# A change to a kernel

A Trainium2 kernel in Tile for eight cores. Each change is traced through the code before it is run; then its result is given, and at the end why.

## The inputs

From the reference program:

~~~python
kernel_name = 'mk_cond_resid_d2_seqx_r2_08221c'
~~~

The reference program's inputs, by name, type and shape, before any split over the cores:

~~~text
x: bfloat16 [4, 1024, 1024]
cond_2048: bfloat16 [4, 1024]
L0_cond_W_emb: bfloat16 [1024, 2048]
L0_cond_b_emb: bfloat16 [2048]
L0_cond_g_norm: bfloat16 [1024]
L0_cond_W_qkv: bfloat16 [1024, 3072]
L0_cond_g_q: bfloat16 [64]
L0_cond_g_k: bfloat16 [64]
L0_cond_W_out: bfloat16 [1024, 1024]
L1_cond_b: bfloat16 [1024]
~~~

## The kernel

This version passes the check below.

~~~python
import concourse.bass as bass
import concourse.tile as tile
from concourse import mybir
from concourse.libnrt import PhysicalAddress, get_dma_mask_from_physical, logical_to_physical_core_id
from concourse.masks import make_identity
BF = mybir.dt.bfloat16
F32 = mybir.dt.float32
A = mybir.AluOpType
AF = mybir.ActivationFunctionType
POOL = mybir.EngineType.Pool
SP = mybir.EngineType.SP
ALL = ("core_a", "core_b", "hbm")
PAIR = ("core_a", "core_b")
def input_shard_spec():
    return {
        "x": (PAIR, None, None),
        "L0_cond_W_emb": (None, ALL),
        "L0_cond_W_out": (None, "hbm"),
        "L1_cond_b": ("hbm",),
    }
LIMIT = 72.0
def _target(arm, r):
    base = arm.logical - arm.logical % 8
    phys = logical_to_physical_core_id(base + r, arm.node_id_4)
    pa = PhysicalAddress.from_phys(phys, node_id=arm.node_id_4)
    return pa, get_dma_mask_from_physical(arm.pa.phys, phys)
def kernel(tc, ins, outs):
    nc = tc.nc
    x, cond = ins["x"], ins["cond_2048"]
    We, be = ins["L0_cond_W_emb"], ins["L0_cond_b_emb"]
    gn, Wqkv = ins["L0_cond_g_norm"], ins["L0_cond_W_qkv"]
    gq, gk = ins["L0_cond_g_q"], ins["L0_cond_g_k"]
    Wo, b1 = ins["L0_cond_W_out"], ins["L1_cond_b"]
    out = outs[0]
    pieces = [(0, 2), (256, 2), (512, 2), (768, 1), (896, 1)]
    gath0 = nc.dram_tensor("gath0", [128, 7, 2, 512], BF, kind="Internal")
    qb = [(0, 256), (256, 256), (512, 256), (768, 128), (896, 128)]
    sq_blk = [(0, 512), (512, 256), (768, 128), (896, 128)]
    trips = [(0, 0, 4), (1, 0, 4), (2, 0, 4), (3, 0, 4), (4, 0, 3), (4, 3, 4)]
    pid = nc.partition_id()
    half = pid & 1
    ENG = mybir.EngineType
    with (
        tc.sbuf_pool(name="sb", bufs=1) as sb,
        tc.sbuf_pool(name="wk", bufs=2) as wk,
        tc.sbuf_pool(name="pt", bufs=3) as pt,
        tc.psum_pool(name="psS", bufs=2) as psS,
        tc.psum_pool(name="psA", bufs=4) as psA,
        tc.manual_schedule(engines={ENG.PE, ENG.Activation, ENG.DVE, ENG.Pool, ENG.SP}),
    ):
        ident = sb.tile([128, 128], BF, name="ident")
        rows = [sb.tile([128, 128], BF, name=f"rows{i}") for i in range(2)]
        We_s = wk.tile([128, 8, 256], BF, name="We_s", tag="We", bufs=1)
        xt = [sb.tile([128, 1024], BF, name=f"xt{i}") for i in range(8)]
        Wall = wk.tile([128, 6, 8, 256], BF, name="Wall", tag="W", bufs=1)
        W_s = [[Wall[:, 2 * i + j] for j in range(2)] for i in range(2)]
        Wv = Wall[:, 4:6].rearrange("p a k c -> p (a k c)").rearrange("p (k c) -> p k c", k=8)
        Wo_s = [sb.tile([128, 4, 512], BF, name=f"Wo{i}") for i in range(2)]
        b1_s = sb.tile([128, 512], BF, name="b1_s")
        oTall = sb.tile([128, 8, 4, 128], BF, name="oT")
        oT = [oTall[:, q0 // 128 : (q0 + n) // 128] for q0, n in qb]
        peer = [
            sb.tile([128, qb[b][1] // 128, p1 - p0, 128], BF, name=f"peer{i}") for i, (b, p0, p1) in enumerate(trips)
        ]
        ssr = sb.tile([128, 8, 2], F32, name="ssr")
        ost = [None, None] + [sb.tile([128, n, 512], BF, name=f"ost{i + 2}") for i, (_, n) in enumerate(pieces[2:])]
        for t in rows:
            nc.vector.memset(t[:], 0.0)
        nc.scalar.dma_start(out=rows[0][0:32, :], in_=cond[:, :].rearrange("b (k c) -> (b k) c", c=128))
        nc.scalar.preload_act_table_set("natural_log_exp_and_others")
        nc.sync.dma_start(out=We_s[:], in_=We[:, :].rearrange("(k p) c -> p k c", p=128))
        nc.scalar.dma_start(out=rows[1][0:16, :], in_=be[:].rearrange("(r c) -> r c", c=128))
        nc.scalar.dma_start(out=rows[1][16:24, :], in_=gn[:].rearrange("(r c) -> r c", c=128))
        for w, g in enumerate((gq, gk)):
            nc.scalar.dma_start(
                out=rows[1][24 + w : 25 + w, :].rearrange("a (d c) -> a d c", d=2),
                in_=g[:].rearrange("(a d c) -> a d c", a=1, d=1).broadcast_to([1, 2, 64]),
            )
        xr = x[0, :, :].rearrange("(n p) d -> p n d", p=128)
        Wr = Wqkv[:, :].rearrange("(k p) c -> p k c", p=128)
        for i in range(4):
            nc.sync.dma_start(out=xt[i][:], in_=xr[:, i, :])
        for w in (1, 0):
            nc.sync.dma_start(out=W_s[w][0][:], in_=Wr[:, :, bass.ds(half * 512 + 1024 * w, 256)])
        for i in range(4, 8):
            nc.sync.dma_start(out=xt[i][:], in_=xr[:, i, :])
        nc.sync.dma_start(out=Wv[:], in_=Wr[:, :, bass.ds(half * 512 + 2048, 512)])
        for w in range(2):
            nc.sync.dma_start(out=W_s[w][1][:], in_=Wr[:, :, bass.ds(half * 512 + 1024 * w + 256, 256)])
        nc.sync.dma_start(
            out=Wo_s[0][:], in_=Wo[bass.ds(half * 512, 512), :].rearrange("(k p) c -> p k c", p=128)
        )
        nc.sync.dma_start(
            out=Wo_s[1][:], in_=Wo[bass.ds(512 - half * 512, 512), :].rearrange("(k p) c -> p k c", p=128)
        )
        nc.sync.dma_start(out=b1_s[:], in_=b1[:].rearrange("(a c) -> a c", a=1).broadcast_to([128, 512]))
        make_identity(nc, ident[:])
        e6 = sb.tile([128, 1], F32, name="e6")
        nc.vector.memset(e6[:], 1e-6)
        with tc.collective(
            replica_groups=[list(range(8))],
            shared_outs=[ssr[:]],
            sems=1,
        ) as cc:
            cps = psA.tile([128, 128], BF, name="cps", tag="acc")
            nc.tensor.transpose(cps[:], rows[0][:], ident[:])
            condT = sb.tile([128, 8, 4], BF, name="condT")
            nc.vector.tensor_copy(condT[:], cps[:, 0:32].rearrange("p (b k) -> p k b", b=4))
            eps = psA.tile([128, 2, 4], F32, name="eps", tag="acc")
            for c in range(2):
                for k in range(8):
                    nc.tensor.matmul(
                        eps[:, c, :],
                        We_s[:, k, 128 * c : 128 * c + 128],
                        condT[:, k, :],
                        start=(k == 0),
                        stop=(k == 7),
                    )
            ssm = sb.tile([128, 2, 4, 2], F32, name="ssm")
            nc.vector.tensor_copy(ssm[:], eps[:].unsqueeze(3).broadcast_to([128, 2, 4, 2]))
            inc = cc.remote_dma_broadcast_einops(
                ssr[:],
                ssm[:].rearrange("p c b d -> p c (b d)"),
                remote_sem=cc.sems[0],
                rearrange="R p c S -> S p R c",
            )
            cc.wait_inc(cc.sems[0], inc, acquire=[ssr[:]])
            vps = psA.tile([128, 128], BF, name="vps", tag="acc")
            nc.tensor.transpose(vps[:], rows[1][:], ident[:])
            vec = sb.tile([128, 26], F32, name="vec")
            ssx = sb.tile([128, 8], F32, name="ssx")
            rx = sb.tile([128, 8], F32, name="rx")
            xnT = wk.tile([128, 8, 1024], BF, name="xnT", tag="xnT", bufs=1)
            dg = {}
            KO = (4, 5, 6, 7, 0, 1, 2, 3)
            def x_stats(i):
                scr = wk.tile([128, 1024], BF, name="scr", tag=f"scr{i % 2}", bufs=1)
                if i % 2 == 0:
                    nc.scalar.activation(scr[:], xt[i][:], AF.Square, accum_out=ssx[:, i : i + 1])
                else:
                    nc.vector.scalar_tensor_tensor(
                        scr[:], xt[i][:], 1.0, xt[i][:], A.mult, A.mult, accum_out=ssx[:, i : i + 1]
                    )
            def x_rms(i, n=1):
                sl = slice(i, i + n)
                nc.scalar.activation(rx[:, sl], ssx[:, sl], AF.Ln, scale=1.0 / 1024, bias=e6[:])
                nc.scalar.activation(rx[:, sl], rx[:, sl], AF.Exp, scale=-0.5)
                for j in range(i, i + n):
                    dg[j] = wk.tile([128, 128], BF, name=f"dg{j}", tag="dg", bufs=4)
                    r1 = rx[:, j : j + 1]
                    if j == 1:
                        nc.scalar.activation(dg[j][:], ident[:], AF.Identity, scale=r1)
                    else:
                        nc.vector.tensor_scalar(dg[j][:], ident[:], r1, None, A.mult)
            def x_tr(ps, i, db):
                c = 128 * (i % 4)
                nc.tensor.matmul(
                    ps[:, c : c + 128], xt[i][:, 128 * db : 128 * db + 128], dg[i][:], start=True, stop=True
                )
            def x_mod(ps, th, db):
                dst = xnT[:, db, 512 * th : 512 * th + 512]
                if db in (0, 1, 4, 6):
                    nc.vector.tensor_scalar(
                        dst, ps, s1[:, db : db + 1], ssb[:, 8 + db : 9 + db], A.mult, A.add
                    )
                else:
                    nc.scalar.activation(
                        dst, ps, AF.Identity, scale=s1[:, db : db + 1], bias=ssb[:, 8 + db : 9 + db]
                    )
            def x_banks(n):
                big = [psS.tile([128, 2, 512], F32, name="psxx", tag="S") for _ in range(2)]
                return [big[i // 2][:, i % 2, :] for i in range(4)] + [
                    psA.tile([128, 512], F32, name="psx", tag="acc")[:] for _ in range(n)
                ]
            x_stats(0)
            x_stats(1)
            nc.vector.tensor_copy(vec[:], vps[:, 0:26])
            x_rms(0)
            x_stats(2)
            x_stats(3)
            for i in range(1, 4):
                x_rms(i)
            ssb = sb.tile([128, 16], F32, name="ssb")
            nc.vector.tensor_tensor(ssb[:], ssr[:].rearrange("p r c -> p (r c)"), vec[:, 0:16], A.add)
            s1 = sb.tile([128, 8], F32, name="s1")
            nc.vector.scalar_tensor_tensor(s1[:], ssb[:, 0:8], 1.0, vec[:, 16:24], A.add, A.mult)
            psx = x_banks(4)
            for i in range(4):
                for db in KO:
                    x_tr(psx[db], i, db)
            for db in KO:
                x_mod(psx[db], 0, db)
            msk = sb.tile([128, 4], BF, name="msk")
            gg = sb.tile([128, 1], F32, name="gg")
            g8 = sb.tile([128, 1], F32, name="g8")
            nc.gpsimd.tensor_tensor(gg[:], vec[:, 24:25], vec[:, 25:26], A.mult)
            nc.gpsimd.tensor_scalar(g8[:], gg[:], 0.125, None, A.mult)
            nc.gpsimd.tensor_tensor(gg[:], gg[:], gg[:], A.mult)
            nc.gpsimd.memset(msk[:], 0.0)
            for hh in range(2):
                sl = slice(64 * hh, 64 * hh + 64)
                nc.gpsimd.memset(msk[sl, hh : hh + 1], 1.0)
                nc.gpsimd.tensor_copy(msk[sl, 2 + hh : 3 + hh], gg[sl, :])
            V = sb.tile([128, 8, 8, 65], BF, name="V")
            nc.gpsimd.memset(V[:, :, :, 64:65], 1.0)
            xpT = sb.tile([128, 4, 1027], BF, name="xpT")
            nc.gpsimd.memset(xpT[:, :, 0:3], 0.0)
            dgc = sb.tile([128, 4, 4, 128], BF, name="dgc")
            wc = sb.tile([128, 4, 4], F32, name="wc")
            nc.gpsimd.tensor_copy(wc[:], condT[:, bass.ds((nc.gpsimd.partition_id() & 1) * 4, 4), :])
            nc.gpsimd.tensor_scalar(wc[:, :, 3:4], wc[:, :, 3:4], 1.0, None, A.add)
            def add_o(m):
                blk = Wo_s[0][:, m, 128 * m : 128 * m + 128]
                nc.gpsimd.tensor_tensor(blk, blk, ident[:], A.add)
            def taps(m):
                for j in range(4):
                    nc.gpsimd.tensor_scalar(dgc[:, m, j, :], ident[:], wc[:, m, j : j + 1], None, A.mult)
            qT = [sb.tile([128, 1024], BF, name=f"qT{p}") for p in range(4)]
            kT = [sb.tile([128, 1024], BF, name=f"kT{p}") for p in range(4)]
            rq = sb.tile([128, 2, 4, 4, 2], BF, name="rq")
            G = sb.tile([128, 2, 4, 4, 2], F32, name="G")
            raw, sq, rb = {}, {}, {}
            def U(p, w, th, late=False):
                ps = psA.tile([128, 512], F32, name="psq", tag="acc")
                for i, k in enumerate(KO):
                    nc.tensor.matmul(
                        ps[:],
                        W_s[w][p // 2][:, k, 128 * (p % 2) : 128 * (p % 2) + 128],
                        xnT[:, k, 512 * th : 512 * th + 512],
                        start=(i == 0),
                        stop=(i == 7),
                    )
                def evac():
                    sq[p, w, th] = wk.tile([128, 512], BF, name="sq", tag="sq", bufs=5)
                    raw[p, w, th] = wk.tile([128, 512], BF, name="raw", tag="raw", bufs=6)
                    nc.scalar.activation(sq[p, w, th][:], ps[:], AF.Square)
                    nc.vector.tensor_copy(raw[p, w, th][:], ps[:])
                if late:
                    return evac
                evac()
            def N1(p, w, th):
                n = 2 if w else 4
                ssq = psA.tile([128, 4, n], F32, name="ssq", tag="acc")
                for i in range(4):
                    nc.tensor.matmul(
                        ssq[:, i, :], sq[p, w, th][:, 128 * i : 128 * i + 128], msk[:, 0:n], start=True, stop=True
                    )
                ln = wk.tile([128, 4, 2], F32, name="ln", tag="ln")
                nc.scalar.activation(ln[:], ssq[:, :, 0:2], AF.Ln, scale=1.0 / 64, bias=e6[:])
                if w:
                    r = wk.tile([128, 4, 2], BF, name="r", tag="r")[:]
                else:
                    r = rq[:, th, p, :, :]
                nc.scalar.activation(r, ln[:], AF.Exp, scale=-0.5)
                if not w:
                    nc.vector.tensor_copy(G[:, th, p, :, :], ssq[:, :, 2:4])
                rb[p, w, th] = wk.tile([128, 4, 2, 64], BF, name="rb", tag="rb", bufs=4)
                nc.gpsimd.tensor_copy(rb[p, w, th][:], r.unsqueeze(3).broadcast_to([128, 4, 2, 64]))
            def N2(p, w, th):
                R = psA.tile([128, 512], F32, name="R", tag="acc")
                for i in range(4):
                    nc.tensor.matmul(
                        R[:, 128 * i : 128 * i + 128], rb[p, w, th][:, i, :, :], ident[:], start=True, stop=True
                    )
                sl = slice(512 * th, 512 * th + 512)
                if w:
                    nc.vector.tensor_tensor(kT[p][:, sl], raw[p, w, th][:], R[:], A.mult)
                else:
                    nc.vector.scalar_tensor_tensor(qT[p][:, sl], raw[p, w, th][:], g8[:], R[:], A.mult, A.mult)
            def VU(t):
                ps = psA.tile([128, 512], F32, name="psv", tag="acc")
                for k in range(8):
                    nc.tensor.matmul(
                        ps[:],
                        xnT[:, k, 128 * t : 128 * t + 128],
                        Wv[:, k, :],
                        start=(k == 0),
                        stop=(k == 7),
                    )
                nc.vector.tensor_copy(V[:, t, :, 0:64], ps[:].rearrange("p (h d) -> p h d", h=8))
            PT = {}
            def S(p, s, kts):
                q0, n = sq_blk[s]
                if (p, s) not in PT:
                    g = {512: 1, 256: 2, 128: 4}[n]
                    t = pt.tile([128, g, 8, 2, n], BF, name="PT", tag="PT")
                    for a in range(g):
                        PT[p + a, s] = t[:, a]
                g = 512 // n
                for k0 in kts[::g]:
                    ps = psS.tile([128, 2, g, n], F32, name="S", tag="S")
                    for j in range(g):
                        for hh in range(2):
                            sl = slice(64 * hh, 64 * hh + 64)
                            nc.tensor.matmul(
                                ps[:, hh, j, :],
                                kT[p][sl, 128 * (k0 + j) : 128 * (k0 + j) + 128],
                                qT[p][sl, q0 : q0 + n],
                                start=True,
                                stop=True,
                            )
                    nc.scalar.activation(
                        PT[p, s][:, k0 : k0 + g, :, :].rearrange("p j h q -> p h j q"), ps[:], AF.Exp
                    )
            def SH(p, b):
                S(p, 0, (2 * b, 2 * b + 1))
            def SQ(p, s, b):
                S(p, s, tuple(range(4 * b, 4 * b + 4)))
            o_t = {}
            def PV(p, b):
                q0, n = qb[b]
                s = max(i for i, (r, _) in enumerate(sq_blk) if r <= q0)
                c0, n = q0 - sq_blk[s][0], n // 128
                o = o_t[p, b] = wk.tile([128, 2, 128], BF, name="o", tag="o", bufs=4)
                ps = psA.tile([128, 2, 2, 65], F32, name="pso", tag="acc")
                for hh in range(2):
                    for a in range(n):
                        for kt in range(8):
                            nc.tensor.matmul(
                                ps[:, hh, a, :],
                                PT[p, s][:, kt, hh, c0 + 128 * a : c0 + 128 * a + 128],
                                V[:, kt, 2 * p + hh, :],
                                start=(kt == 0),
                                stop=(kt == 7),
                            )
                rc = wk.tile([128, 2, 2, 1], F32, name="rc", tag="rc")
                nc.vector.reciprocal(rc[:, :, 0:n, :], ps[:, :, 0:n, 64:65])
                nc.vector.tensor_tensor(
                    o[:, 0:n, :].rearrange("p a (h d) -> p h a d", h=2),
                    ps[:, :, 0:n, 0:64],
                    rc[:, :, 0:n, :].broadcast_to([128, 2, n, 64]),
                    A.mult,
                )
            def OT(p, b):
                n = qb[b][1]
                tp = psA.tile([128, 256], BF, name="tp", tag="acc")
                for a in range(n // 128):
                    nc.tensor.transpose(tp[:, 128 * a : 128 * a + 128], o_t[p, b][:, a, :], ident[:])
                dst, src = oT[b][:, :, p, :], tp[:, 0:n].rearrange("p (a q) -> p a q", q=128)
                if guarded:
                    return nc.vector.copy_predicated(dst, keep[:, 0 : n // 128, :], src)
                return nc.vector.tensor_copy(dst, src)
            ones = sb.tile([128, 1], BF, name="ones")
            nc.gpsimd.memset(ones[:], 1.0)
            keep = sb.tile([128, 2, 128], mybir.dt.uint8, name="keep")
            nc.gpsimd.memset(keep[:], 1)
            nsafe = sb.tile([1, 1], mybir.dt.int32, name="nsafe")
            guarded = []
            okt = []
            def bound():
                b2 = wk.tile([128, 64], F32, name="b2", tag="cvacc", bufs=3)
                ok = wk.tile([128, 64], BF, name="ok", tag="ok", bufs=1)
                r2 = rq[:].rearrange("p t a i h -> p (t a i h)")
                nc.vector.tensor_tensor(b2[:], r2, r2, A.mult)
                nc.vector.tensor_tensor(b2[:], b2[:], G[:].rearrange("p t a i h -> p (t a i h)"), A.mult)
                nc.vector.tensor_scalar(ok[:], b2[:], LIMIT * LIMIT, None, A.is_le)
                okt.append(ok)
            def count():
                ps = psA.tile([1, 64], F32, name="nok", tag="acc")
                nc.tensor.matmul(ps[:], ones[:], okt[0][:], start=True, stop=True)
                nf = wk.tile([1, 1], F32, name="nf", tag="nf", bufs=1)
                nc.vector.reduce_sum(nf[:], ps[:], axis=mybir.AxisListType.X)
                nc.vector.tensor_copy(nsafe[:], nf[:])
            def slow():
                safe = nc.values_load(
                    nsafe[0:1, 0:1],
                    engines=[ENG.PE, ENG.Activation, ENG.DVE, ENG.Pool, ENG.SP],
                    skip_runtime_bounds_check_because="a count, only compared",
                )
                guarded.append(1)
                with tc.If(safe < 8192):
                    nc.vector.memset(keep[:], 0)
                    with tc.For_i(0, 8, 1) as i:
                        for p in range(4):
                            slow_tile(i, p)
            def slow_tile(i, p):
                osl = wk.tile([128, 4, 2, 64], BF, name="osl", tag="rb", bufs=4)
                qs = wk.tile([128, 512], BF, name="qs", tag="raw", bufs=6)
                nc.scalar.copy(qs[:, 0:128], qT[p][:, bass.ds(i * 128, 128)])
                for hh in range(2):
                    sl = slice(64 * hh, 64 * hh + 64)
                    mx = wk.tile([128, 3], F32, name="mx", tag="mx", bufs=1)
                    pss = []
                    for j in range(2):
                        ps = psA.tile([128, 512], F32, name="Ss", tag="acc")
                        nc.tensor.matmul(
                            ps[:], qs[sl, 0:128], kT[p][sl, 512 * j : 512 * j + 512], start=True, stop=True
                        )
                        nc.vector.reduce_max(mx[:, j : j + 1], ps[:], axis=mybir.AxisListType.X)
                        pss.append(ps)
                    nc.vector.tensor_reduce(mx[:, 2:3], mx[:, 0:2], axis=mybir.AxisListType.X, op=A.max, negate=True)
                    et = []
                    for j in range(2):
                        tp = psA.tile([128, 4, 128], BF, name="tp", tag="acc")
                        e = wk.tile([128, 512], BF, name="e", tag="raw", bufs=6)
                        nc.scalar.activation(e[:], pss[j][:], AF.Exp, bias=mx[:, 2:3])
                        for k in range(4):
                            nc.tensor.transpose(tp[:, k, :], e[:, 128 * k : 128 * k + 128], ident[:])
                        et.append(wk.tile([128, 4, 128], BF, name="et", tag="sq", bufs=5))
                        nc.vector.tensor_copy(et[j][:], tp[:])
                    op = psA.tile([128, 2, 2, 65], F32, name="pso", tag="acc")
                    for kt in range(8):
                        nc.tensor.matmul(
                            op[:, 0, 0, :], et[kt // 4][:, kt % 4, :], V[:, kt, 2 * p + hh, :], start=(kt == 0), stop=(kt == 7)
                        )
                    nc.vector.reciprocal(mx[:, 0:1], op[:, 0, 0, 64:65])
                    nc.vector.tensor_scalar(osl[:, 0, hh, :], op[:, 0, 0, 0:64], mx[:, 0:1], None, A.mult)
                tp = psA.tile([128, 256], BF, name="tp", tag="acc")
                nc.tensor.transpose(tp[:, 0:128], osl[:, 0, :, :].rearrange("p h d -> p (h d)"), ident[:])
                nc.vector.tensor_copy(oTall[:, bass.ds(i, 1), p, :], tp[:, 0:128].unsqueeze(1))
            def send_o(i):
                b, p0, p1 = trips[i]
                for arm in tc.SwitchCoreId([POOL], n=128):
                    pa, mask = _target(arm, (arm.logical % 8) ^ 1)
                    cc.remote_dma(
                        peer[i][:],
                        oT[b][:, :, p0:p1, :],
                        remote_sem=cc.sems[i],
                        pid=pa.pnc,
                        routing_id=pa.rid,
                        dma_engine_mask=mask,
                    )
                    cc.wait_inc(cc.sems[i], bin(mask).count("1"), acquire=[peer[i][:]])
            ops = {}
            pe_half = nc.tensor.partition_id() & 1
            def OPa(b, m, np=4):
                t0, n = qb[b]
                ps = ops[b, m] = psA.tile([128, 512], F32, name="psu", tag="acc")
                ms = slice(128 * m, 128 * m + 128)
                for p in range(np):
                    nc.tensor.matmul(ps[:, 0:n], Wo_s[0][:, p, ms], oT[b][:, :, p, :], start=(p == 0), stop=False)
                for i in range(n // 128):
                    nc.tensor.matmul(
                        ps[:, 128 * i : 128 * i + 128],
                        xt[t0 // 128 + i][:, bass.ds(pe_half * 512 + 128 * m, 128)],
                        ident[:],
                        start=False,
                        stop=False,
                    )
            def OPb(i, m):
                b, p0, p1 = trips[i]
                t0, n = qb[b]
                ps = ops[b, m]
                ms = slice(128 * m, 128 * m + 128)
                for p in range(p0, p1):
                    nc.tensor.matmul(ps[:, 0:n], Wo_s[1][:, p, ms], peer[i][:, :, p - p0, :], start=False, stop=(p == 3))
                if p1 == 4:
                    if b < 2 or (b > 2 and m % 2):
                        nc.scalar.copy(xpT[:, m, 3 + t0 : 3 + t0 + n], ps[:, 0:n])
                    else:
                        nc.vector.tensor_copy(xpT[:, m, 3 + t0 : 3 + t0 + n], ps[:, 0:n])
            def OPc(b, m):
                n = qb[b][1]
                nc.tensor.matmul(
                    ops[b, m][:, 0:n], Wo_s[0][:, 3, 128 * m : 128 * m + 128], oT[b][:, :, 3, :], start=False, stop=False
                )
            def OP(b, m):
                OPa(b, m)
                OPb(b, m)
            def CV(t):
                for pc, (r0, n) in enumerate(pieces):
                    if r0 <= 128 * t < r0 + 128 * n:
                        break
                i = t - r0 // 128
                ps = psA.tile([128, 512], F32, name="psc", tag="acc")
                t0 = 128 * t
                for m in range(4):
                    for j in range(4):
                        nc.tensor.matmul(
                            ps[:, 128 * m : 128 * m + 128],
                            xpT[:, m, t0 + j : t0 + j + 128],
                            dgc[:, m, j, :],
                            start=(j == 0),
                            stop=(j == 3),
                        )
                nc.vector.tensor_tensor(ost[pc][:, i, :], ps[:], b1_s[:], A.add)
            cva = {}
            ost01 = wk.tile([128, 2, 2, 512], BF, name="ost01", tag="We", bufs=1)
            ost[0:2] = ost01[:, 0], ost01[:, 1]
            pend = []
            def CVA(pc, m):
                t0 = pieces[pc][0]
                if m == 0:
                    cva[pc] = wk.tile([128, 4, 256], BF, name="cvy", tag=f"scr{pc % 2}", bufs=1)
                acc = wk.tile([128, 256], F32, name="cvacc", tag="cvacc", bufs=3)
                nc.scalar.activation(acc[:], xpT[:, m, t0 : t0 + 256], AF.Identity, scale=wc[:, m, 0:1])
                pend.append((pc, m, acc))
            def CVD():
                while pend:
                    pc, m, acc = pend.pop(0)
                    t0 = pieces[pc][0]
                    for j in range(1, 4):
                        dst = cva[pc][:, m, :] if j == 3 else acc[:]
                        nc.vector.scalar_tensor_tensor(
                            dst, xpT[:, m, t0 + j : t0 + j + 256], wc[:, m, j : j + 1], acc[:], A.mult, A.add
                        )
            def CVT(pc):
                for i in range(2):
                    ps = psA.tile([128, 512], BF, name="psc", tag="acc")
                    for m in range(4):
                        nc.tensor.transpose(
                            ps[:, 128 * m : 128 * m + 128], cva[pc][:, m, 128 * i : 128 * i + 128], ident[:]
                        )
                    nc.vector.tensor_tensor(ost[pc][:, i, :], ps[:], b1_s[:], A.add)
            def OV(b, m):
                OP(b, m)
                CVD()
                CVA(b, m)
            def send_out(pc):
                sem = cc.sems[6 + pc]
                for arm in tc.SwitchCoreId([POOL], n=128):
                    r = arm.logical % 8
                    if r:
                        pa, mask = _target(arm, 0)
                        cc.remote_dma(
                            gath[pc][:, r - 1, :, :],
                            ost[pc][:],
                            remote_sem=sem,
                            pid=pa.pnc,
                            routing_id=pa.rid,
                            dma_engine_mask=mask,
                        )
                    else:
                        tot = sum(
                            bin(get_dma_mask_from_physical(_target(arm, k)[0].phys, arm.pa.phys)).count("1")
                            for k in range(1, 8)
                        )
                        cc.wait_inc(sem, tot, acquire=[gath[pc]])
            def copy_out(pc, ks, after=None):
                r0, n = pieces[pc]
                orows = out[:, r0 : r0 + 128 * n, :].rearrange("b (i p) (h c) -> b h p i c", p=128, h=2)
                for arm in tc.SwitchCoreId([SP], n=128):
                    if arm.logical % 8:
                        continue
                    first = None
                    if ks == "rest":
                        first = nc.sync.dma_start(
                            out=out[1:4, r0 : r0 + 128, :].rearrange("b p (h c) -> p b h c", h=2),
                            in_=gath[pc][:, 1:7, 0, :].rearrange("p (b h) c -> p b h c", h=2),
                        )
                    else:
                        for k in ks:
                            one = nc.sync.dma_start(
                                out=orows[k // 2, k % 2], in_=gath[pc][:, k - 1, :, :] if k else ost[pc][:]
                            )
                            first = first or one
                    if after is not None:
                        tc.add_manual_dep(
                            first.ins,
                            after.ins.name,
                            mybir.DependencyInfo(mybir.DependencyClass.Sync, mybir.DependencyReason.DATA),
                            reason="the o exchange goes first",
                        )
            e1 = U(0, 1, 0, True)
            e2 = U(0, 0, 0, True)
            e3 = U(1, 1, 0, True)
            for i in range(4, 8):
                x_stats(i)
            x_rms(4, 4)
            e1()
            psx = x_banks(0)
            for db in range(4):
                for i in range(4, 8):
                    x_tr(psx[db], i, db)
            e2()
            e3()
            N1(0, 1, 0)
            N1(0, 0, 0)
            for db in range(4):
                x_mod(psx[db], 1, db)
            def x_late(db):
                ps = psA.tile([128, 512], F32, name="psx", tag="acc")
                for i in range(4, 8):
                    x_tr(ps, i, db)
                x_mod(ps[:], 1, db)
            U(1, 0, 0)
            x_late(4); x_late(5)
            N2(0, 1, 0)
            VU(0)
            N2(0, 0, 0)
            x_late(6); x_late(7)
            VU(1)
            SH(0, 0); U(0, 1, 1); N1(1, 1, 0); N1(1, 0, 0)
            SH(0, 1); U(1, 1, 1); N1(0, 1, 1); VU(2); N2(0, 1, 1); VU(3); N2(1, 1, 0)
            SH(0, 2); VU(4); N1(1, 1, 1); N2(1, 0, 0)
            SH(0, 3); VU(5); N2(1, 1, 1)
            SH(1, 0); VU(6); U(2, 1, 0)
            SH(1, 1); VU(7); N1(2, 1, 0)
            SH(1, 2); U(2, 0, 0); N2(2, 1, 0)
            SH(1, 3); N1(2, 0, 0); U(2, 1, 1); N2(2, 0, 0); PV(0, 0)
            SH(2, 0); N1(2, 1, 1); U(3, 1, 0); N2(2, 1, 1)
            SH(2, 1); PV(0, 1); U(3, 0, 0); N1(3, 1, 0)
            SH(2, 2); U(3, 1, 1); N2(3, 1, 0); N1(3, 0, 0); OT(0, 0)
            SH(2, 3); N1(3, 1, 1); PV(1, 0); N2(3, 0, 0); OT(0, 1); U(0, 0, 1)
            SH(3, 0); PV(1, 1); N1(0, 0, 1); N2(3, 1, 1); OT(1, 0); U(1, 0, 1)
            for m in range(4):
                add_o(m)
            SH(3, 1); N2(0, 0, 1); U(2, 0, 1); N1(1, 0, 1); OT(1, 1)
            SH(3, 2); N1(2, 0, 1); PV(2, 0); N2(1, 0, 1); U(3, 0, 1); N2(2, 0, 1)
            SH(3, 3); N1(3, 0, 1); PV(2, 1); OT(2, 0)
            bound()
        g1 = wk.tile([128, 8, 2, 512], BF, name="g1", tag="xnT", bufs=1)
        gw = wk.tile([128, 24, 512], BF, name="gw", tag="W", bufs=1)
        g4 = sb.tile([128, 7, 1, 512], BF, name="g4")
        gath = [
            gath0[:, :, :, :],
            g1[:, 0:7],
            gw[:, 0:14].rearrange("p (k n) c -> p k n c", n=2),
            gw[:, 14:21].rearrange("p (k n) c -> p k n c", n=1),
            g4[:],
        ]
        with tc.collective(
            replica_groups=[list(range(8))], shared_outs=[*[t[:] for t in peer], *gath], sems=11
        ) as cc:
            SQ(0, 1, 0); PV(3, 0); OT(2, 1); N2(3, 0, 1)
            count()
            SQ(0, 1, 1); OT(3, 0); PV(3, 1)
            slow()
            SQ(1, 1, 0); OT(3, 1)
            send_o(0)
            send_o(1)
            PV(0, 2)
            SQ(1, 1, 1); OT(0, 2); OV(0, 0)
            taps(0)
            SQ(2, 1, 0); PV(1, 2); OV(0, 1); OT(1, 2)
            taps(1)
            SQ(2, 1, 1); OV(0, 2); OV(0, 3)
            taps(2)
            SQ(3, 1, 0); PV(2, 2); OV(1, 0); OT(2, 2)
            taps(3)
            SQ(3, 1, 1); OV(1, 1); CVT(0)
            send_out(0)
            copy_out(0, range(8))
            OV(1, 2)
            SQ(0, 2, 0); SQ(0, 2, 1); PV(3, 2); OV(1, 3); OT(3, 2)
            send_o(2)
            SQ(1, 2, 0); SQ(1, 2, 1); CVD(); PV(0, 3)
            SQ(2, 2, 0); SQ(2, 2, 1); PV(1, 3); OT(0, 3); CVT(1)
            send_out(1)
            copy_out(1, range(8))
            SQ(3, 2, 0); SQ(3, 2, 1); OV(2, 0); OT(1, 3); PV(2, 3)
            SQ(0, 3, 0); SQ(0, 3, 1); OV(2, 1); OT(2, 3); PV(3, 3)
            SQ(1, 3, 0); SQ(1, 3, 1); OV(2, 2); OT(3, 3)
            send_o(3)
            PV(0, 4)
            SQ(2, 3, 0); SQ(2, 3, 1); OV(2, 3); CVD(); OT(0, 4); PV(1, 4)
            SQ(3, 3, 0); SQ(3, 3, 1); OP(3, 0); OP(3, 1); CVT(2)
            send_out(2)
            OT(1, 4); PV(2, 4); OP(3, 2); OP(3, 3); OT(2, 4)
            send_o(4)
            PV(3, 4); CV(6)
            last = OT(3, 4)
            send_o(5)
            send_out(3)
            copy_out(2, range(8), last)
            copy_out(3, (0, 1))
            copy_out(3, "rest")
            for m in range(4):
                OPa(4, m, 3)
            for m in range(4):
                OPc(4, m)
                OPb(4, m)
            for m in range(4):
                OPb(5, m)
            CV(7)
            send_out(4)
            copy_out(4, (0, 1))
            copy_out(4, "rest")
~~~

## The check

Each version is built for the chip and then run in the instruction-level simulator with its race detector on. The run must end, and the outputs must be finite and agree with the reference within bounds. A version can fail by a data race, a semaphore race, a deadlock, NaN or inf, wrong values, a read of memory that it has not written, or a refusal by the build. The simulator fills memory that was never written with NaN and refuses most reads of bytes that still belong to an earlier tile. Tile gives a tile its slot at its first write; tiles of one tag take their slots in the order in which the code first writes them, while other ready work may be reordered; a deadlock over slots is found when the kernel is built.

## Change 1, to the kernel above

~~~diff
--- before.py
+++ after.py
@@ -95,8 +95,6 @@
         )
         nc.sync.dma_start(out=b1_s[:], in_=b1[:].rearrange("(a c) -> a c", a=1).broadcast_to([128, 512]))
         make_identity(nc, ident[:])
-        e6 = sb.tile([128, 1], F32, name="e6")
-        nc.vector.memset(e6[:], 1e-6)
         with tc.collective(
             replica_groups=[list(range(8))],
             shared_outs=[ssr[:]],
@@ -128,7 +126,7 @@
             vps = psA.tile([128, 128], BF, name="vps", tag="acc")
             nc.tensor.transpose(vps[:], rows[1][:], ident[:])
             vec = sb.tile([128, 26], F32, name="vec")
-            ssx = sb.tile([128, 8], F32, name="ssx")
+            ssx = sb.tile([128, 16], F32, name="ssx")
             rx = sb.tile([128, 8], F32, name="rx")
             xnT = wk.tile([128, 8, 1024], BF, name="xnT", tag="xnT", bufs=1)
             dg = {}
@@ -136,22 +134,27 @@
             def x_stats(i):
                 scr = wk.tile([128, 1024], BF, name="scr", tag=f"scr{i % 2}", bufs=1)
                 if i % 2 == 0:
-                    nc.scalar.activation(scr[:], xt[i][:], AF.Square, accum_out=ssx[:, i : i + 1])
+                    nc.scalar.activation(scr[:], xt[i][:], AF.Square, scale=1.0 / 32, accum_out=ssx[:, i : i + 1])
                 else:
                     nc.vector.scalar_tensor_tensor(
-                        scr[:], xt[i][:], 1.0, xt[i][:], A.mult, A.mult, accum_out=ssx[:, i : i + 1]
-                    )
-            def x_rms(i, n=1):
-                sl = slice(i, i + n)
-                nc.scalar.activation(rx[:, sl], ssx[:, sl], AF.Ln, scale=1.0 / 1024, bias=e6[:])
-                nc.scalar.activation(rx[:, sl], rx[:, sl], AF.Exp, scale=-0.5)
-                for j in range(i, i + n):
-                    dg[j] = wk.tile([128, 128], BF, name=f"dg{j}", tag="dg", bufs=4)
-                    r1 = rx[:, j : j + 1]
-                    if j == 1:
-                        nc.scalar.activation(dg[j][:], ident[:], AF.Identity, scale=r1)
-                    else:
-                        nc.vector.tensor_scalar(dg[j][:], ident[:], r1, None, A.mult)
+                        scr[:], xt[i][:], 1.0 / 1024, xt[i][:], A.mult, A.mult, accum_out=ssx[:, i : i + 1]
+                    )
+            def x_diag(i):
+                dg[i] = wk.tile([128, 128], BF, name=f"dg{i}", tag="dg", bufs=4)
+                nc.gpsimd.tensor_scalar(dg[i][:], ident[:], rx[:, i : i + 1], None, A.mult)
+            def x_head(i):
+                scr = wk.tile([128, 2, 512], BF, name="scr", tag=f"scr{i % 2}", bufs=1)
+                nc.scalar.activation(
+                    scr[:, 0, :], xt[i][:, 0:512], AF.Square, scale=1.0 / 32, accum_out=ssx[:, i : i + 1]
+                )
+                nc.vector.scalar_tensor_tensor(
+                    scr[:, 1, :], xt[i][:, 512:1024], 1.0 / 1024, xt[i][:, 512:1024], A.mult, A.mult,
+                    accum_out=ssx[:, 8 + i : 9 + i],
+                )
+                c = slice(i, i + 1)
+                nc.vector.scalar_tensor_tensor(rx[:, c], ssx[:, c], 1e-6, ssx[:, 8 + i : 9 + i], A.add, A.add)
+                nc.gpsimd.tensor_scalar(rx[:, c], rx[:, c], -0.5, None, A.pow)
+                x_diag(i)
             def x_tr(ps, i, db):
                 c = 128 * (i % 4)
                 nc.tensor.matmul(
@@ -172,14 +175,10 @@
                 return [big[i // 2][:, i % 2, :] for i in range(4)] + [
                     psA.tile([128, 512], F32, name="psx", tag="acc")[:] for _ in range(n)
                 ]
-            x_stats(0)
-            x_stats(1)
+            x_head(0)
             nc.vector.tensor_copy(vec[:], vps[:, 0:26])
-            x_rms(0)
-            x_stats(2)
-            x_stats(3)
             for i in range(1, 4):
-                x_rms(i)
+                x_head(i)
             ssb = sb.tile([128, 16], F32, name="ssb")
             nc.vector.tensor_tensor(ssb[:], ssr[:].rearrange("p r c -> p (r c)"), vec[:, 0:16], A.add)
             s1 = sb.tile([128, 8], F32, name="s1")
@@ -199,7 +198,7 @@
             nc.gpsimd.memset(msk[:], 0.0)
             for hh in range(2):
                 sl = slice(64 * hh, 64 * hh + 64)
-                nc.gpsimd.memset(msk[sl, hh : hh + 1], 1.0)
+                nc.gpsimd.memset(msk[sl, hh : hh + 1], 1.0 / 64)
                 nc.gpsimd.tensor_copy(msk[sl, 2 + hh : 3 + hh], gg[sl, :])
             V = sb.tile([128, 8, 8, 65], BF, name="V")
             nc.gpsimd.memset(V[:, :, :, 64:65], 1.0)
@@ -245,13 +244,13 @@
                     nc.tensor.matmul(
                         ssq[:, i, :], sq[p, w, th][:, 128 * i : 128 * i + 128], msk[:, 0:n], start=True, stop=True
                     )
-                ln = wk.tile([128, 4, 2], F32, name="ln", tag="ln")
-                nc.scalar.activation(ln[:], ssq[:, :, 0:2], AF.Ln, scale=1.0 / 64, bias=e6[:])
                 if w:
                     r = wk.tile([128, 4, 2], BF, name="r", tag="r")[:]
                 else:
                     r = rq[:, th, p, :, :]
-                nc.scalar.activation(r, ln[:], AF.Exp, scale=-0.5)
+                ms = wk.tile([128, 4, 2], F32, name="ms", tag="ln")
+                nc.vector.tensor_copy(ms[:], ssq[:, :, 0:2])
+                nc.gpsimd.tensor_scalar(r, ms[:], 1e-6, -0.5, A.add, A.pow)
                 if not w:
                     nc.vector.tensor_copy(G[:, th, p, :, :], ssq[:, :, 2:4])
                 rb[p, w, th] = wk.tile([128, 4, 2, 64], BF, name="rb", tag="rb", bufs=4)
@@ -412,6 +411,8 @@
                 b, p0, p1 = trips[i]
                 for arm in tc.SwitchCoreId([POOL], n=128):
                     pa, mask = _target(arm, (arm.logical % 8) ^ 1)
+                    if mask != _target(arm, 0)[1]:
+                        mask &= ~_target(arm, 0)[1]
                     cc.remote_dma(
                         peer[i][:],
                         oT[b][:, :, p0:p1, :],
@@ -457,14 +458,14 @@
             def OP(b, m):
                 OPa(b, m)
                 OPb(b, m)
-            def CV(t):
+            def CV(t, m0=0, m1=4):
                 for pc, (r0, n) in enumerate(pieces):
                     if r0 <= 128 * t < r0 + 128 * n:
                         break
                 i = t - r0 // 128
                 ps = psA.tile([128, 512], F32, name="psc", tag="acc")
                 t0 = 128 * t
-                for m in range(4):
+                for m in range(m0, m1):
                     for j in range(4):
                         nc.tensor.matmul(
                             ps[:, 128 * m : 128 * m + 128],
@@ -473,7 +474,8 @@
                             start=(j == 0),
                             stop=(j == 3),
                         )
-                nc.vector.tensor_tensor(ost[pc][:, i, :], ps[:], b1_s[:], A.add)
+                cs = slice(128 * m0, 128 * m1)
+                nc.vector.tensor_tensor(ost[pc][:, i, cs], ps[:, cs], b1_s[:, cs], A.add)
             cva = {}
             ost01 = wk.tile([128, 2, 2, 512], BF, name="ost01", tag="We", bufs=1)
             ost[0:2] = ost01[:, 0], ost01[:, 1]
@@ -506,15 +508,15 @@
                 OP(b, m)
                 CVD()
                 CVA(b, m)
-            def send_out(pc):
-                sem = cc.sems[6 + pc]
+            def send_out(pc, c0=0, c1=512):
+                sem = cc.sems[6 + pc + (c0 > 0)]
                 for arm in tc.SwitchCoreId([POOL], n=128):
                     r = arm.logical % 8
                     if r:
                         pa, mask = _target(arm, 0)
                         cc.remote_dma(
-                            gath[pc][:, r - 1, :, :],
-                            ost[pc][:],
+                            gath[pc][:, r - 1, :, c0:c1],
+                            ost[pc][:, :, c0:c1],
                             remote_sem=sem,
                             pid=pa.pnc,
                             routing_id=pa.rid,
@@ -525,23 +527,26 @@
                             bin(get_dma_mask_from_physical(_target(arm, k)[0].phys, arm.pa.phys)).count("1")
                             for k in range(1, 8)
                         )
-                        cc.wait_inc(sem, tot, acquire=[gath[pc]])
-            def copy_out(pc, ks, after=None):
+                        cc.wait_inc(sem, tot, acquire=[gath[pc][:, :, :, c0:c1]])
+            def copy_out(pc, ks, after=None, c0=0, c1=512):
                 r0, n = pieces[pc]
-                orows = out[:, r0 : r0 + 128 * n, :].rearrange("b (i p) (h c) -> b h p i c", p=128, h=2)
+                orows = out[:, r0 : r0 + 128 * n, :].rearrange("b (i p) (h c) -> b h p i c", p=128, h=2)[..., c0:c1]
                 for arm in tc.SwitchCoreId([SP], n=128):
                     if arm.logical % 8:
                         continue
                     first = None
                     if ks == "rest":
-                        first = nc.sync.dma_start(
-                            out=out[1:4, r0 : r0 + 128, :].rearrange("b p (h c) -> p b h c", h=2),
-                            in_=gath[pc][:, 1:7, 0, :].rearrange("p (b h) c -> p b h c", h=2),
-                        )
+                        src = gath[pc][:, 1:7, 0, c0:c1].rearrange("p (b h) c -> p b h c", h=2)
+                        dst = out[1:4, r0 : r0 + 128, :].rearrange("b p (h c) -> p b h c", h=2)[..., c0:c1]
+                        if c1 - c0 == 512:
+                            first = nc.sync.dma_start(out=dst, in_=src)
+                        else:
+                            for h in range(2):
+                                first = nc.sync.dma_start(out=dst[:, :, h, :], in_=src[:, :, h, :])
                     else:
                         for k in ks:
                             one = nc.sync.dma_start(
-                                out=orows[k // 2, k % 2], in_=gath[pc][:, k - 1, :, :] if k else ost[pc][:]
+                                out=orows[k // 2, k % 2], in_=gath[pc][:, k - 1, :, c0:c1] if k else ost[pc][:, :, c0:c1]
                             )
                             first = first or one
                     if after is not None:
@@ -556,7 +561,9 @@
             e3 = U(1, 1, 0, True)
             for i in range(4, 8):
                 x_stats(i)
-            x_rms(4, 4)
+            nc.gpsimd.tensor_scalar(rx[:, 4:8], ssx[:, 4:8], 1e-6, -0.5, A.add, A.pow)
+            for i in range(4, 8):
+                x_diag(i)
             e1()
             psx = x_banks(0)
             for db in range(4):
@@ -610,7 +617,7 @@
             g4[:],
         ]
         with tc.collective(
-            replica_groups=[list(range(8))], shared_outs=[*[t[:] for t in peer], *gath], sems=11
+            replica_groups=[list(range(8))], shared_outs=[*[t[:] for t in peer], *gath], sems=12
         ) as cc:
             SQ(0, 1, 0); PV(3, 0); OT(2, 1); N2(3, 0, 1)
             count()
@@ -631,38 +638,52 @@
             SQ(3, 1, 1); OV(1, 1); CVT(0)
             send_out(0)
             copy_out(0, range(8))
-            OV(1, 2)
-            SQ(0, 2, 0); SQ(0, 2, 1); PV(3, 2); OV(1, 3); OT(3, 2)
+            SQ(0, 2, 0); SQ(0, 2, 1); PV(3, 2); OV(1, 2); OT(3, 2)
             send_o(2)
-            SQ(1, 2, 0); SQ(1, 2, 1); CVD(); PV(0, 3)
+            SQ(1, 2, 0); SQ(1, 2, 1); OV(1, 3); PV(0, 3)
+            CVD()
             SQ(2, 2, 0); SQ(2, 2, 1); PV(1, 3); OT(0, 3); CVT(1)
             send_out(1)
-            copy_out(1, range(8))
-            SQ(3, 2, 0); SQ(3, 2, 1); OV(2, 0); OT(1, 3); PV(2, 3)
-            SQ(0, 3, 0); SQ(0, 3, 1); OV(2, 1); OT(2, 3); PV(3, 3)
-            SQ(1, 3, 0); SQ(1, 3, 1); OV(2, 2); OT(3, 3)
+            copy_out(1, range(4))
+            SQ(3, 2, 0); SQ(3, 2, 1); OV(2, 0); OT(1, 3)
+            SQ(0, 3, 0); SQ(0, 3, 1); OV(2, 1); PV(2, 3)
+            SQ(1, 3, 0); SQ(1, 3, 1); OV(2, 2); OT(2, 3); PV(3, 3)
+            SQ(2, 3, 0); SQ(2, 3, 1); OV(2, 3)
+            CVD()
+            last = OT(3, 3)
             send_o(3)
+            copy_out(1, range(4, 8), last)
             PV(0, 4)
-            SQ(2, 3, 0); SQ(2, 3, 1); OV(2, 3); CVD(); OT(0, 4); PV(1, 4)
-            SQ(3, 3, 0); SQ(3, 3, 1); OP(3, 0); OP(3, 1); CVT(2)
+            SQ(3, 3, 0); SQ(3, 3, 1); PV(1, 4); OT(0, 4); CVT(2)
             send_out(2)
-            OT(1, 4); PV(2, 4); OP(3, 2); OP(3, 3); OT(2, 4)
+            PV(2, 4); OT(1, 4); OT(2, 4)
             send_o(4)
-            PV(3, 4); CV(6)
+            PV(3, 4); OP(3, 0); OP(3, 1)
             last = OT(3, 4)
             send_o(5)
+            copy_out(2, range(8), last)
+            OP(3, 2); OP(3, 3)
+            for m in range(2):
+                OPa(4, m, 3)
+            CV(6)
             send_out(3)
-            copy_out(2, range(8), last)
             copy_out(3, (0, 1))
             copy_out(3, "rest")
-            for m in range(4):
-                OPa(4, m, 3)
-            for m in range(4):
+            OPa(4, 2, 3)
+            for m in range(2):
                 OPc(4, m)
                 OPb(4, m)
-            for m in range(4):
                 OPb(5, m)
-            CV(7)
-            send_out(4)
-            copy_out(4, (0, 1))
-            copy_out(4, "rest")
+            OPa(4, 3, 3)
+            CV(7, 0, 2)
+            send_out(4, 0, 256)
+            copy_out(4, (0, 1), None, 0, 256)
+            copy_out(4, "rest", None, 0, 256)
+            for m in range(2, 4):
+                OPc(4, m)
+                OPb(4, m)
+                OPb(5, m)
+            CV(7, 2, 4)
+            send_out(4, 256, 512)
+            copy_out(4, (0, 1), None, 256, 512)
+            copy_out(4, "rest", None, 256, 512)
~~~

### Trace

1. Hunks in order.
- `e6` and its memset go.
- `ssx` widens from 8 to 16 columns.
- `x_stats` scales inside the square. `x_rms` becomes `x_diag` and `x_head`, touching `rx`, `dg` (4 slots) and tags scr0/scr1.
- The head calls become `x_head(0..3)`.
- `msk` columns 0:2 become 1/64.
- `N1` swaps Ln/Exp for a DVE copy `ms` (tag ln) and a GpSimd `add, pow`.
- `send_o` trims its DMA mask.
- `CV` takes a range of m.
- `send_out` and `copy_out` take a column range. The semaphore is `6 + pc + (c0 > 0)`.
- `x_rms(4, 4)` becomes one pow and four `x_diag`.
- `sems` goes from 11 to 12.
- The tail schedule is reordered.

2. Removed names. `e6` was read in `x_rms` and in `N1`; both reads are gone. No `x_rms` call remains: `x_rms(0)`, the loop and `x_rms(4, 4)` are all replaced. No dangling name.

3. Statistics arithmetic. `AF.Square, scale=1.0 / 32` gives x²/1024, and the DVE form `x * 1/1024 * x` gives the same. `x_head(i)` puts the first half in `ssx[:, i]` and the second in `ssx[:, 8 + i]`. For i = 0..3 these are columns 0–3 and 8–11; `x_stats(4..7)` writes 4–7. Columns 12–15 are never written. Are they read? The reads are `ssx[:, c]`, `ssx[:, 8+i]` and `ssx[:, 4:8]`, so no. The result `(ss + 1e-6 + ss2) ** -0.5` equals the old Ln/Exp value.

4. scr slots. `[128, 2, 512]` BF is 2048 bytes, the same as `[128, 1024]` BF. ACT writes half 0 and DVE half 1 of one tile, which are disjoint regions. `x_head(2)` reuses scr0 only after both writes of `x_head(0)`; neither waits on anything later, so no cycle forms.

5. GpSimd operands. `rx`, `ident`, `dg`, `ms`, `r` and `ssx` are all SBUF. Does any new Pool op touch PSUM? `ssq` is PSUM, but `nc.vector.tensor_copy(ms[:], ssq[:, :, 0:2])` moves it first, and G is still copied by DVE. The Trainium skill forbids GpSimd any PSUM access (PSUM page), and that holds. A pointer scalar on GpSimd already stands in `taps`. Whether `A.pow` is accepted on GpSimd is not stated by the Trainium skill; no printed line refuses it, so this remains a small open risk.

6. Pool dependencies through SBUF. In `x_head`, pow writes `rx` and `x_diag` reads it in the same partitions. The Trainium skill's GPSIMD page warns of stale reads only where another Q7 core wrote the partitions. Here each lane reads its own, and Tile adds waits besides. Closed.

7. Pool order and `dg`, 4 slots. Order: pow and diag for 0..3, then gg, g8, msk, V, xpT, wc, ones, keep, then pow 4:8 and diag 4..7. `dg4` waits for the PE reads of `dg0`. Those need `psx` banks: two S tiles and four acc tiles. The acc slots held by cps, eps and vps are freed by DVE copies. DVE issues the head-0 operations, the vec copy, heads 1–3, then ssb. Does any of these wait on Pool's later work? The DVE head operations wait on ACT only, and ssb on the broadcast that Pool issued earlier. `gg` on Pool needs vec, which DVE gives without waiting on Pool's `dg4`. No cycle.

8. `N1`. msk columns 0:2 = 1/64, exact in bf16, so `ssq` is the mean square; then +1e-6 and pow −0.5, as before. Columns 2:4 still hold gg², and `G` reads those alone. `ones` for `count` is a separate tile. So `bound` sees the same rq² · G. `rq` is now written by Pool and read by DVE in `bound`, after `N1(3, 0, 1)`: a tracked dependency. `r` keeps its 2 slots, and its writer and reader are both on Pool.

9. `send_o` masks. `mask &= ~_target(arm, 0)[1]` is skipped where the two masks are equal. The wait uses `bin(mask).count("1")` from this core's mask, while the increments come from the partner's. Do the counts match? For r = 1 the partner is 0, so the masks are equal and stay whole. For r = 0, `_target(arm, 0)` is the core itself, so equality of the 0→0 and 0→1 masks decides it. If they differ with overlap, core 0 sends fewer than core 1 expects. For 2↔3, 4↔5 and 6↔7, both sides subtract their own mask to core 0. `get_dma_mask_from_physical` is left out, so this cannot be settled. A mask of 0 would need the partner mask to lie strictly inside the mask to core 0; that is not shown either.

10. Semaphores. Whole pieces 0–3 use 6..9. Piece 4 uses 10 for c0 = 0 and 6+4+1 = 11 for c0 = 256. `sems=12` covers 0..11 and none is shared. `tot` is computed from the unmasked masks, and `send_out` sends unmasked, so those agree.

11. Split shapes. Remote piece: `gath[4][:, r-1, :, 0:256]` is [128,1,256], as is `ost[4][:, :, 0:256]`. `copy_out` rest: src is [128,3,2,256] from indices 1..6 (cores 2..7), dst is out[1:4], sent per h as [128,3,256]. Cores 0 and 1 go through `orows[0, 0/1]`. Both halves cover 512 columns. Each acquire names the half that is then read.

12. `CV` halves. `CV(7, 0, 2)` writes bank columns 0:256 and reads only `ps[:, cs]`, so no unwritten PSUM is read. It reads xpT[:, m, 896..1026] for m = 0, 1. `OPb(5, m)` for these wrote 899..1026, and OP(3, m) wrote up to 898. The second half has the same pattern for m = 2, 3. `CV(6)` follows all of OP(3, *).

13. Tail accumulation: `OPa(4, m, 3)` starts, `OPc` adds p = 3, `OPb(4, m)` adds peers 0..2 with no stop, and `OPb(5, m)` adds peer 3 with stop and evacuates. Each has its own bank, so the `first_mm` of one clears nothing in another.

14. acc slots, four: ops(4,0) and ops(4,1) held, psc of CV(6) third, ops(4,2) next. Then 4,0 and 4,1 evacuate, ops(4,3) comes, then psc. At most four are live, and each needed release lies earlier in order. No deadlock.

15. Reordered middle. OV(1,2) and OV(1,3) move later, with a `CVD()` before CVT(1); OV(2,3) is followed by `CVD()` before CVT(2). `pend` is empty at each CVT. `o` slots: PV(0,4) follows OT(3,3), and at most about two o tiles wait. PT: the eighth tile (0,3) needs (0,1), last read at PV(1,2). Fine.

16. Cross-core order. Every core issues send_o(2), send_out(1), send_o(3), send_out(2), send_o(4), send_o(5), send_out(3). A core's output piece needs only exchanges placed before it: piece 2 uses trip 2, piece 3 trip 3. Core 0 waiting for a piece cannot hold back an exchange that piece needs. `copy_out(1, range(4, 8), last)` waits on DVE's OT(3,3), which does not depend on later SP work.

17. Weighing. No fault is certain. The riskiest new access is the half read of gath[4], closed by `sem = cc.sems[6 + pc + (c0 > 0)]` and its own acquire. The open points are the popcount match in `send_o` and `pow` on GpSimd (a refusal). The expected result is a pass.

Verdict before the run: it passes the check (chance of passing: 76 in 100).

### Result

The version was refused by the build.

~~~text
AssertionError: tensor_scalar on nc.gpsimd: op0=pow and op1=bypass must each be one of bypass, add, subtract, mult, max, min, is_equal, is_gt, is_ge, is_le, is_lt, the Pool engine's TENSOR_SCALAR op set (neuron-cc: NCC_IXCG966 "Instruction engine check failed (Pool)"; a bit-vector op pair is a Vector-engine-only form there, NCC_IBIR766). not_equal and the bit-vector ops run on nc.vector.tensor_scalar; divide, pow, mod and abs_max on neither engine's tensor_scalar
~~~

## Trying a fix

Step 5 left this open and step 17 named it: `op0=pow`, `op1=bypass` is `x_head`'s line. `N1` and the `rx[:, 4:8]` line carry `pow` too. The message bars `pow` on both engines' `tensor_scalar`, so ScalarE must supply Ln and Exp, with `e6` restored for the latter two.

~~~diff
--- before.py
+++ after.py
@@ -96,4 +96,6 @@
         nc.sync.dma_start(out=b1_s[:], in_=b1[:].rearrange("(a c) -> a c", a=1).broadcast_to([128, 512]))
         make_identity(nc, ident[:])
+        e6 = sb.tile([128, 1], F32, name="e6")
+        nc.vector.memset(e6[:], 1e-6)
         with tc.collective(
             replica_groups=[list(range(8))],
@@ -154,5 +156,6 @@
                 c = slice(i, i + 1)
                 nc.vector.scalar_tensor_tensor(rx[:, c], ssx[:, c], 1e-6, ssx[:, 8 + i : 9 + i], A.add, A.add)
-                nc.gpsimd.tensor_scalar(rx[:, c], rx[:, c], -0.5, None, A.pow)
+                nc.scalar.activation(rx[:, c], rx[:, c], AF.Ln)
+                nc.scalar.activation(rx[:, c], rx[:, c], AF.Exp, scale=-0.5)
                 x_diag(i)
             def x_tr(ps, i, db):
@@ -250,6 +253,6 @@
                     r = rq[:, th, p, :, :]
                 ms = wk.tile([128, 4, 2], F32, name="ms", tag="ln")
-                nc.vector.tensor_copy(ms[:], ssq[:, :, 0:2])
-                nc.gpsimd.tensor_scalar(r, ms[:], 1e-6, -0.5, A.add, A.pow)
+                nc.scalar.activation(ms[:], ssq[:, :, 0:2], AF.Ln, bias=e6[:])
+                nc.scalar.activation(r, ms[:], AF.Exp, scale=-0.5)
                 if not w:
                     nc.vector.tensor_copy(G[:, th, p, :, :], ssq[:, :, 2:4])
@@ -562,5 +565,6 @@
             for i in range(4, 8):
                 x_stats(i)
-            nc.gpsimd.tensor_scalar(rx[:, 4:8], ssx[:, 4:8], 1e-6, -0.5, A.add, A.pow)
+            nc.scalar.activation(rx[:, 4:8], ssx[:, 4:8], AF.Ln, bias=e6[:])
+            nc.scalar.activation(rx[:, 4:8], rx[:, 4:8], AF.Exp, scale=-0.5)
             for i in range(4, 8):
                 x_diag(i)
~~~

No `pow` is left. The inputs are already means, so Ln needs no scale, and `x_head` has already added 1e-6. Each ScalarE step waits only for earlier work, so no cycle appears; `e6` costs 32 bytes per partition. ScalarE may read `ssq` in PSUM. The main risk is a fault that the refusal hid, above all the trimmed masks in `send_o`, whose counts the printed code does not settle. Chance of passing: 80 in 100.

The patched version passed the check.

The pass confirms that, with all three powers off Pool, the build accepts the rest and the outputs agree; the patched version was not run on a chip. The patch cures the fault. It gives up moving the powers from ScalarE to Pool. "so ScalarE must supply Ln and Exp" is too strong: the message excludes only `tensor_scalar`, not every other instruction. The `send_o` masks remain as the change left them.

## Why change 1 failed

The deciding rule comes from the build's message: both operations of a Pool `tensor_scalar` must be in a listed set that lacks the power, and moving the call to the Vector engine's `tensor_scalar` would not help. Before the change these lines were safe because ScalarE formed each power with `AF.Ln` and `AF.Exp`, and Pool's `tensor_scalar` calls used only `A.mult` and `A.add`.

On a chip. The build refuses this version, so no program exists and nothing reaches a chip.

The trace in hindsight. Step 5 went wrong in its weighing. It asked whether `A.pow` is accepted on GpSimd and left it "a small open risk" because "no printed line refuses it". Absence of a rule was treated as near-permission, and step 17 still expected a pass.

The printed code gave a warning: `A.pow` was new on that instruction in three places, with no precedent in the kernel. That is a warning, not proof; the op set itself had to be known.

Step 3 overstates slightly: the new power equals the Ln/Exp form mathematically, not bit for bit. Step 15 says that `pend` is empty at each CVT, which is false for `CVT(0)`: `OV(1, 1)` has just run `CVD()` and then `CVA(1, 1)`, so one entry of piece 1 waits. It does no harm, because the `CVD()` in `OV(1, 0)` has drained the last entry of piece 0. Step 7 says that the DVE head operations wait on ACT only; those that read `xt[i]` also wait for its load from `nc.sync`, which depends on no later Pool work, so its conclusion stands. Step 9's question about `send_o` masks concerns lines that the patched version keeps unchanged, and no mismatch appeared in its run; that settles nothing about a chip.

To carry over. When a change moves arithmetic to a Pool `tensor_scalar`, check each of its two operations against that instruction's own op set; `pow` is not in it, nor in that of the Vector engine's `tensor_scalar`.
